# A change to a kernel

A Trainium2 kernel in raw Bass. Each change is traced through the code before it is run; then its result is given, and at the end why.

## The inputs

From the reference program:

~~~python
kernel_name = 'mk_hybrid_d1_jaxref_r8_1c411d'
~~~

The reference program's inputs, by name, type and shape:

~~~text
L0_attn_a_x: float32 [16, 256, 128]
L0_attn_a_W_q: float32 [128, 128]
L0_attn_a_W_k: float32 [128, 128]
L0_attn_a_W_v: float32 [128, 128]
L0_attn_b_qkv_w: float32 [384, 128]
L0_attn_b_qkv_b: float32 [384]
L0_attn_b_out_w: float32 [128, 128]
L0_attn_b_out_b: float32 [128]
L0_ffn_gate_w: float32 [128, 8]
L0_ffn_gate_b: float32 [8]
L0_ffn_sh_w1: float32 [128, 512]
L0_ffn_sh_b1: float32 [512]
L0_ffn_sh_w2: float32 [512, 128]
L0_ffn_sh_b2: float32 [128]
L0_ffn_ew1: float32 [8, 128, 512]
L0_ffn_eb1: float32 [8, 512]
L0_ffn_ew2: float32 [8, 512, 128]
L0_ffn_eb2: float32 [8, 128]
~~~

## The kernel

This version passes the check below. Parts that the changes do not touch are left out, as marked.

~~~python
from contextlib import ExitStack
import concourse.bass as bass
from concourse import mybir
F32 = mybir.dt.float32
F16 = mybir.dt.float16
I32 = mybir.dt.int32
ALU = mybir.AluOpType
ACT = mybir.ActivationFunctionType
AX_X = mybir.AxisListType.X
ds = bass.ds
def build(nc, x, W_q, W_k, W_v, qkv_w, qkv_b, out_w, out_b, gate_w, gate_b, sh_w1, sh_b1, sh_w2,
          sh_b2, ew1, eb1, ew2, eb2, out):
    NBATCH, SEQ, D = x.shape
    P = 128
    T = NBATCH * SEQ // P
    CB = SEQ // P
    E, _, I = ew1.shape
    NE = E + 1
    CH = I // P
    TOPK = 2
    BT = 2
    BR = BT * P
    NBLK = (TOPK * T * P + E * (BR - 1)) // BR
    LOOPED = (NBLK - 3) // 4
    REST = NBLK - 4 * LOOPED
    NT = NBLK * BT
    NS = T // BT
    AHEAD = (10, 10)
    RW = 2 * D + 2 * E
    ER = T * P + BR
# ... lines 31 to 36 stand in the diff
    PARTS = ((0, 2 * GT), (2 * GT, GT), (3 * GT, GT))
    STORES = ((0, 4), (4, 4), (8, 4), (12, 2), (14, 2))
    NEXT = ((0, 2), (2, 2), (4, 4), (8, 8), (16, 8), (24, 8))
    NHEAD, HD = 16, D // 16
    HG = NHEAD // 4
    assert (D, CB, HD) == (128, 2, 8) and REST == 3 and NS % 4 == 0 and GB == 4
    XS = 8.0
    WS = 64.0
    PS = XS * WS
    KX = 16384.0
    RND = 12582912.0
    def mid(n):
        return (n - 1) / (2.0 * n)
    MIDDLE = T * P // 2
    assert MIDDLE <= 2048
    B2 = 0
    BG = B2 + D
    BV = BG + E
    BO = BV + D
    BN = BO + D
    ctx = ExitStack()
    with ctx:
        def sb(name, shape, dt):
            return ctx.enter_context(nc.sbuf_tensor(name, shape, dt))
        def sem(name):
            return ctx.enter_context(nc.semaphore(name))
        xres = sb("xres", [P, T, D], F32)
        xn = sb("xn", [P, T, D], F32)
        hl = sb("hl", [P, T, RW], F16)
        xT = sb("xT", [P, T, 2 * P], F16)
        w1s = sb("w1s", [P, NE, 2, I], F16)
        w2s = sb("w2s", [P, E, 2, CH * D], F16)
        w2f = sb("w2f", [P, CH * D], F32)
        bt = sb("bt", [P, BN], F16)
        b1T = sb("b1T", [P, NE * CH], F32)
        b2s = sb("b2s", [P, E, D], F32)
        gws = sb("gws", [P, 2, E], F16)
        waT = sb("waT", [P, 2, 3 * D], F16)
        wbT = sb("wbT", [P, 2, 4 * D], F16)
        place16 = sb("place16", [P, 2, 2, 4 * P], F16)
        qkb = sb("qkb", [P, 2], F32)
        kxrow = sb("kxrow", [P, 1], F32)
# ... lines 79 to 122 left out
        yst = sb("yst", [P, 4, BT, D], F32)
        gy = sb("gy", [P, 4, 4, D], F32)
        didx = sb("didx", [P, 4, BT], I32)
        prob = sb("prob", [P, T, E], F32)
        slot_f = sb("slot_f", [P, TOPK, 2 * GT], F32)
# ... lines 128 to 130 left out
        bdonef = sb("bdonef", [P, NBLK], F32)
        brow = sb("brow", [P, NBLK], F32)
        brow_i = sb("brow_i", [P, NBLK], I32)
        rt = [sb(f"rt{i}", [P, T, E], F32) for i in range(3)]
        mask = [sb(f"mask{k}", [P, T, E], F32) for k in range(TOPK)]
        mask16 = sb("mask16", [P, E, T], F16)
        rs = [sb(f"rs{i}", [P, T], F32) for i in range(3)]
        topp = sb("topp", [P, TOPK, T], F32)
        wtop = sb("wtop", [P, TOPK, T], F32)
# ... lines 140 to 142 left out
        slot = sb("slot", [P, TOPK, T], F32)
        blk = sb("blk", [P, TOPK, T], F32)
        blk16 = sb("blk16", [P, T, TOPK], F16)
        row16 = sb("row16", [P, T, TOPK], F16)
        slot_i = sb("slot_i", [P, TOPK, T], I32)
        bexp = sb("bexp", [P, NBLK, E], F32)
        bexpf = sb("bexpf", [P, NBLK], F32)
        bexp_i = sb("bexp_i", [P, NBLK], I32)
        tok_i = sb("tok_i", [P, NT], I32)
        onerow = sb("onerow", [P, 2, 4, TOPK, P], F16)
        oneblk = sb("oneblk", [P, 2, 4, TOPK, NT], F16)
        ps = ctx.enter_context(nc.psum_tensor("ps", [P, 8, 512], F32))
        rows_dram = nc.dram_tensor("rows0", [T * P, 2 * D], F16, kind="Internal").ap()
        y_dram = nc.dram_tensor("ysorted0", [NT * P, D], F32, kind="Internal").ap()
        region_dram = nc.dram_tensor("rows1", [E * ER + BR, RW], F16, kind="Internal").ap()
        ytok_dram = nc.dram_tensor("ytok1", [TOPK * T * P, D], F32, kind="Internal").ap()
        erow = gy[:, :, :, :].rearrange("p v u d -> p (v u d)").bitcast(F16)[:, 0:4 * BT * RW].rearrange(
            "p (v t n) -> p v t n", v=4, t=BT)
        shifted = onerow[:, :, :, :, :].rearrange("p u c k n -> p (u c k n)").bitcast(F32)[:, 0:T * E].rearrange(
            "p (t e) -> p t e", t=T)
        bdone = onerow[:, :, :, :, :].rearrange("p u c k n -> p (u c k n)").bitcast(F32)[
            :, T * E:T * E + NBLK * E].rearrange("p (n e) -> p n e", n=NBLK)
        hl_dest = hl[:, :, :].rearrange("p t n -> p (t n)").bitcast(I32).rearrange(
            "p (t n) -> p t n", t=T)[:, :, D:D + E]
        erow_dest = gy[:, :, :, :].rearrange("p v u d -> p (v u d)").bitcast(I32)[:, 0:2 * BT * RW].rearrange(
            "p (v t n) -> p v t n", v=4, t=BT)[:, :, :, D:D + E]
# ... lines 169 to 171 left out
        chosen = rt[2][:, :, :].rearrange("p (k t) e -> p k t e", k=TOPK)
# ... lines 173 to 198 left out
        ytok = part(0, 4 * TOPK * GC * D).rearrange("p (v k c d) -> p v k c d", v=4, k=TOPK, c=GC)
# ... lines 200 to 208 left out
        for at, n, b in ((B2, D, sh_b2), (BV, D, qkv_b[2 * D:3 * D]), (BO, D, out_b), (BG, E, gate_b)):
            rows = min(P, n)
            BIASES.append((at, n, rows, col, b.rearrange("(p c) -> p c", p=rows)))
            col += n // rows
# ... lines 213 to 234 left out
            var = sem("ln_var")
            merge = sem("ln_merge")
            by_act = sem("ln_by_act")
            rstd = sem("ln_rstd")
            norm = sem("ln_norm")
            hi = sem("ln_hi")
            lo = sem("ln_lo")
            turned = sem("ln_turned")
            xT = sem("ln_xT")
            xTv = sem("ln_xTv")
            added = sem("ln_added")
        class Next:
            combined = sem("n_combined")
            stats = sem("n_stats")
            merge = sem("n_merge")
            var = sem("n_var")
            rstd = sem("n_rstd")
            norm = sem("n_norm")
            hi = sem("n_hi")
            lo = sem("n_lo")
            turned = sem("n_turned")
            xT = sem("n_xT")
        class Post:
            merge = sem("p_merge")
            var = sem("p_var")
            std = sem("p_std")
            rstd = sem("p_rstd")
            norm = sem("p_norm")
            hi = sem("p_hi")
            lo = sem("p_lo")
            added = sem("p_added")
            turned = sem("p_turned")
            xT = sem("p_xT")
            logits = sem("p_logits")
            gate = sem("p_gate")
            shifted = sem("p_shifted")
            exp = sem("p_exp")
            mask = sem("p_mask")
            rank = sem("p_rank")
            ranked = sem("p_ranked")
            slot = sem("p_slot")
            step = sem("p_step")
            summed = sem("p_summed")
            table = sem("p_table")
            padded = sem("p_padded")
            sent = sem("p_sent")
            load = [sem(f"p_load{v}") for v in range(4)]
            didx = sem("p_didx")
            y_in = [sem(f"p_y_in{v}") for v in range(4)]
        class Mix:
            qkv = sem("a_qkv")
            qv = sem("a_qv")
            ssq = sem("a_ssq")
            std = sem("a_std")
            clamped = sem("a_clamped")
            rnorm = sem("a_rnorm")
            kv = sem("a_kv")
            mean = sem("a_mean")
            qg = sem("a_qg")
            done = sem("a_done")
        class Moe:
            def __init__(self, r):
                self.ahead = AHEAD[r]
                if r == 0:
                    self.logits = sem("m0_logits")
                    self.shifted = sem("m0_shifted")
                    self.exp = sem("m0_exp")
                    self.step = sem("m0_step")
                    self.mask = sem("m0_mask")
                    self.rank = sem("m0_rank")
                    self.onehot = sem("m0_onehot")
                    self.inblk = sem("m0_inblk")
                    self.numbered = sem("m0_numbered")
                    self.index = sem("m0_index")
                    self.tok = sem("m0_tok")
                    self.rows_out = sem("m0_rows_out")
                    self.gath = [sem(f"m0_gath{u}") for u in range(4)]
                    self.ygath = [sem(f"m0_ygath{u}") for u in range(4)]
                self.up = sem(f"m{r}_up")
                self.gelu = sem(f"m{r}_gelu")
                self.hi = sem(f"m{r}_hi")
                self.split = sem(f"m{r}_split")
                self.down = sem(f"m{r}_down")
                self.y = sem(f"m{r}_y")
                self.turn = sem(f"m{r}_turn")
                self.xg = sem(f"m{r}_xg")
                self.y_out = [sem(f"m{r}_y_out{u}") for u in range(4)]
                self.half = sem(f"m{r}_half")
                self.last = sem(f"m{r}_last")
        VBATCH = (NBATCH - 7, NBATCH - 5, NBATCH - 3, NBATCH - 1)
        SBATCH = [b for b in range(NBATCH) if b not in VBATCH]
        def copied(r, b):
            if b in VBATCH:
                return Ln.xTv, len(VBATCH) * r + VBATCH.index(b) + 1
            return Ln.xT, len(SBATCH) * r + SBATCH.index(b) + 1
        moe = [Moe(r) for r in range(2)]
        class Att:
            zeroed = sem("t_zeroed")
            full = sem("t_full")
            hi = sem("t_hi")
            qk = sem("t_qk")
            band = sem("t_band")
            stack = sem("t_stack")
            v = sem("t_v")
            score = sem("t_score")
            mx = sem("t_mx")
            neghi = sem("t_neghi")
            neg = sem("t_neg")
            q2 = sem("t_q2")
            scoreT = sem("t_scoreT")
            prob = sem("t_prob")
            pv = sem("t_pv")
            oT = sem("t_oT")
            rsum = sem("t_rsum")
            attn = sem("t_attn")
            ahi = sem("t_ahi")
            alo = sem("t_alo")
            done = sem("t_done")
        AT = {"back0": 1, "turn": 2, "maxima1": 2, "QK": 4, "values": 5, "back1": 6, "Q0": 7, "Q1": 9, "attn": 9,
              "maxima0": 10, "K0": 12, "out": 12, "K1": 14}
        ORDER = tuple(AT)
        POSTS = {7: {6: ("P", 0), 11: ("P", 1)}, 8: {6: ("P", 2), 11: ("P", 3)},
                 11: {0: ("P", 4), 6: ("P", 5), 8: ("P", 6), 11: ("P", 7), 13: ("gate", 7)}, 12: {8: ("rank", 0)},
                 14: {6: ("P", 8), 8: ("P", 9), 11: ("P", 10), 12: ("P", 11), 15: ("gate", 11)}, 15: {9: ("rank", 1)}}
        VARS = {5: 0, 9: 1, 13: 2}
        STACKS = {"Q0": (0, 0), "Q1": (0, 1), "K0": (1, 0), "K1": (1, 1)}
        BANDS = {7: ("Q0", 0), 8: ("Q0", 1), 9: ("Q1", 2), 10: ("Q1", 3), 12: ("K0", 1), 13: ("K0", 0), 14: ("K1", 3),
                 15: ("K1", 2)}
        FILLS = 3
        def place(name):
            return [x for x in ORDER if x in STACKS].index(name)
        def reader(name, b):
            if isinstance(name, tuple):
                kind, n = name
                if kind == "P":
                    return (Post.xT, n + 1) if n in (0, 8) else (Post.gate, n)
                return (Post.gate if kind == "gate" else Post.ranked), n + 1
            if name in STACKS:
                return Att.stack, 4 * (b + 2) + place(name) + 1
            return {"turn": (Next.xT, b + 3), "QK": (Att.qk, b + 3), "values": (Att.v, b + 2),
                    "maxima1": (Att.q2, 2 * b + 2), "maxima0": (Att.q2, 2 * b + 3),
# ... lines 376 to 424 left out
        YB = [ps[:, 6 + u, 0:BT * D].rearrange("p (k d) -> p k d", k=BT) for u in range(2)]
# ... lines 426 to 442 left out
        def pads():
            return pad[:, :].unsqueeze(1).to_broadcast([P, BT, RW])
        def turn_of(m, n):
            return n if n < m.ahead else NBLK + n
# ... lines 447 to 449 left out
        def _(sp):
            for g in range(NG):
                sp.dma_start(batches(xrows, g), batches(xd, g)).then_inc(x_in[g], 16)
            for i, w in enumerate((W_q, W_k, W_v)):
                sp.dma_start(wnat[:, i, :], w).then_inc(wnat_in, 16)
            sp.dma_start(wnat[:, 3:6, :], qkv_w.rearrange("(m p) d -> p m d", p=P)).then_inc(wnat_in, 16)
            sp.dma_start(wnat[:, 6, :], out_w).then_inc(wnat_in, 16)
            sp.dma_start(gstage, gate_w).then_inc(wnat_in, 16)
            sp.dma_start(b1nat[0:E * CH, :], eb1.rearrange("e (c p) -> (e c) p", p=P)).then_inc(wnat_in, 16)
            sp.dma_start(b1nat[E * CH:NE * CH, :], sh_b1.rearrange("(c p) -> c p", p=P)).then_inc(wnat_in, 16)
            for at, n, rows, c, b in BIASES:
                sp.dma_start(bnat[0:rows, c:c + n // rows], b).then_inc(bias_in, 16)
            for j in range(2):
                sp.dma_start(qkb[:, j:j + 1], qkv_b[j * D:(j + 1) * D].rearrange("(p c) -> p c", p=P))\
                    .then_inc(qkb_in, 16)
            sp.dma_start(b2s[:, :, :], eb2.unsqueeze(0).to_broadcast([P, E, D])).then_inc(b2_in, 16)
            def expert(e, u, w1, w2):
                sp.dma_start(wstage[:, u, 0, :], w1).then_inc(ewt_in[u], 16)
                sp.dma_start(wstage[:, u, 1, :].rearrange("p (c d) -> p c d", c=CH), w2).then_inc(ewt_in[u], 16)
            def one(w, e):
                return w[ds(e, 1), :, :].rearrange("a p n -> (a p) n")
            def two_of(e):
                return one(ew1, e), one(ew2, e).rearrange("(c p) d -> p c d", p=P)
            for u in range(2):
                expert(u, u, *two_of(u))
            with sp.Fori(0, (E - 2) // 2) as i:
                for u in range(2):
                    sp.wait_ge(ewt_used, 2 * i + u + 1)
                    expert(0, u, *two_of(2 * i + 2 + u))
            sp.wait_ge(bias_lo, 1)
            for at, n, rows, c, b in BIASES:
                for r, half in ((0, bhi), (1, blo)):
                    sp.dma_start(bt[r:r + 1, at:at + n], half[0:rows, c:c + n // rows]).then_inc(bias_rows, 16)
            sp.wait_ge(ewt_used, E - 1)
            expert(E, 0, sh_w1, sh_w2.rearrange("(c p) d -> p c d", p=P))
            sp.wait_ge(const_made, 2)
            sp.dma_start(block_rows(E * ER), pads()).then_inc(Post.padded, 16)
            def store_rows():
                m, l = moe[0], Ln
                rows = rows_dram.rearrange("(t p) n -> p t n", p=P)
                for g in range(NG):
                    sp.wait_ge(l.lo, NG + g + 1)
                    sp.dma_start(group(rows, g), group(hl, g)[:, :, 0:2 * D]).then_inc(m.rows_out, 16)
                ys = y_dram.rearrange("(n k p) d -> p n k d", p=P, k=BT)
                def store(n, u):
                    sp.wait_ge(m.y, 2 + m.ahead + n + 1)
                    sp.dma_start(ys[:, ds(n, 1), :, :], yst[:, u:u + 1, :, :]).then_inc(m.y_out[u], 16)
                with sp.Fori(0, LOOPED) as i:
                    for u in range(4):
                        store(4 * i + u, u)
                for u in range(REST):
                    store(4 * LOOPED + u, u)
            def registers(tile, n, k, most):
                return nc.values_load_multi_w_load_instructions(
                    tile[0:1, ds(n, k)], engines=[mybir.EngineType.SP], min_val=0, max_val=most,
                    skip_runtime_bounds_check_because="VectorE kept it within 0 and that")[1]
            def load_blocks():
                sp.wait_ge(Post.table, 1)
                ends = registers(pad_i, 0, E, E * ER - BR)
                for x in range(E):
                    sp.dma_start(block_rows(ends[x]), pads()).then_inc(Post.padded, 16)
                sp.wait_ge(Post.padded, 16 * (E + 1))
                sp.wait_ge(Post.sent, 16 * TOPK * T)
                def fetch(n, v, row):
                    if not (isinstance(n, int) and n < 4):
                        sp.wait_ge(moe[1].turn, n - 3)
                        sp.wait_ge(Post.didx, n - 3)
                    sp.dma_start(erow[:, v, :, :], block_rows(row)).then_inc(Post.load[v], 16)
                rows = registers(brow_i, 0, 4, E * ER)
                for v in range(4):
                    fetch(v, v, rows[v])
                with sp.Fori(1, LOOPED) as i:
                    rows = registers(brow_i, 4 * i, 4, E * ER)
                    for v in range(4):
                        fetch(4 * i + v, v, rows[v])
                rows = registers(brow_i, 4 * LOOPED, REST, E * ER)
                for v in range(REST):
                    fetch(4 * LOOPED + v, v, rows[v])
            def load_results():
                m = moe[1]
                for u in range(4):
                    sp.wait_ge(m.y_out[u], 16 * BT * len(range(u, NBLK, 4)))
                ys = ytok_dram.rearrange("(k p t) d -> k p t d", k=TOPK, p=P)
                for f in range(NC):
                    if f >= 4:
                        sp.wait_ge(m.last, GC * (f - 3))
                    for k in range(TOPK):
                        sp.dma_start(ytok[:, f % 4, k, :, :], ys[k, :, GC * f:GC * (f + 1), :])\
                            .then_inc(Post.y_in[f % 4], 16)
            store_rows()
            load_blocks()
            load_results()
            for first, n in STORES:
                sp.wait_ge(moe[1].last, CB * (first + n))
                sp.dma_start(od[:, ds(first, n), :], xrows[:, ds(first, n), :]).then_inc(stored, 16)
            sp.wait_ge(stored, 16 * len(STORES))
        @block.gpsimd
        def _(pool):
            steps = [0]
            def link(ins):
                steps[0] += 1
                ins.then_inc(pool_step, 1)
                pool.wait_ge(pool_step, steps[0])
            pool.iota(part_i[:, 0:1], pattern=[[0, 1]], base=0, channel_multiplier=1)
            pool.iota(iota_i[:, :], pattern=[[1, P]], base=0, channel_multiplier=0)
            pool.iota(ids_i[:, :], pattern=[[P, T]], base=-MIDDLE, channel_multiplier=1)
            pool.iota(idt_i[:, :], pattern=[[1, T]], base=0, channel_multiplier=T)
            pool.iota(eb_i[:, :], pattern=[[ER, E]], base=0, channel_multiplier=0)
            pool.iota(pad_dest, pattern=[[0, E]], base=NO_ROW, channel_multiplier=0)
# ... lines 559 to 586 left out
            link(pool.tensor_tensor(iota_m[:, :], iota_m[:, :], iota_f[:, 0:E], ALU.add))
            def half(w, e, h):
                return w[:, ds(e, 1), h, :]
            def split_expert(e, u, loads):
                before = steps[0] + 4 * e
                shared = isinstance(e, int)
                pool.wait_ge(ewt_in[u], loads)
                for n, w in ((1, 0), (2, 1)):
                    o = w2f[:, :] if shared and w else wstage[:, u, w, :]
                    pool.tensor_tensor(o, wstage[:, u, w, :], cWS[:, 0:1].to_broadcast([P, I]),
                                       ALU.mult).then_inc(pool_step, 1)
                for n, w, dst in ((1, 0, w1s), (2, 1, w2s))[:1 if shared else 2]:
                    pool.wait_ge(pool_step, before + n)
                    pool.tensor_copy(half(dst, e, 0), wstage[:, u, w:w + 1, :]).then_inc(pool_step, 1)
                pool.wait_ge(pool_step, before + (3 if shared else 4))
                last = pool.tensor_tensor(half(w1s, e, 1), wstage[:, u, 0:1, :], half(w1s, e, 0), ALU.subtract)
                if not shared:
                    last = pool.tensor_tensor(half(w2s, e, 1), wstage[:, u, 1:2, :], half(w2s, e, 0), ALU.subtract)
                last.then_inc(ewt_used, 1)
            with pool.Fori(0, E // 2) as i:
                for u in range(2):
                    split_expert(2 * i + u, u, 32 * (i + 1))
            split_expert(E, 0, 32 * (E // 2 + 1))
            steps[0] += 4 * NE - 1
            pool.memset(place16[:, :, :, :], 0.0)
            link(pool.memset(vx[:, :, :, :, :], 0.0))
            pool.memset(vx[:, :, :, :, HD:HD + 1], 1.0)
            for j, halves in ((0, (0, 0, 1)), (1, (0, 1, 0))):
                for rep, h in enumerate(halves):
                    last = pool.tensor_copy(
                        place16[:, j, h, :].rearrange("p (h s) -> p h s", s=32)[:, :, rep * HD:(rep + 1) * HD],
                        ident16[:, :].rearrange("p (h d) -> p h d", d=HD))
            last.then_inc(slots_made, 1)
            def moe_rows():
                m = moe[0]
                for u in range(4):
                    pool.sem_inc(m.y_out[u], 16)
                pool.wait_ge(m.tok, 1)
                def fetch_rows(f):
                    if f >= 4:
                        pool.wait_ge(m.turn, f - 3)
                    for t in range(BT):
                        n = BT * f + t
                        pool.indirect_dma_start(grow[:, BT * (f % 4) + t, :], None, rows_dram,
                                                bass.IndirectOffsetOnAxis(ap=tok_i[:, n:n + 1], axis=0))\
                            .then_inc(m.gath[f % 4], 16)
                pool.wait_ge(m.rows_out, 16 * NG)
                for f in range(NBLK):
                    fetch_rows(f)
                for u in range(4):
                    pool.wait_ge(m.y_out[u], 16 * (len(range(u, NBLK, 4)) + 1))
            def fetch_y(f):
                for c in range(CB):
                    for k in range(TOPK):
                        t = CB * f + c
                        pool.indirect_dma_start(gy[:, f % 4, TOPK * c + k, :], None, y_dram,
                                                bass.IndirectOffsetOnAxis(ap=slot_i[:, k, t:t + 1], axis=0))\
                            .then_inc(moe[0].ygath[f % 4], 16)
            def combine(f):
                link(pool.tensor_tensor(two(xres, f), two(xres, f), two(xn, f), ALU.add))
                pool.wait_ge(moe[0].ygath[f % 4], 64 * (f // 4 + 1))
                y = gy[:, f % 4, :, :].rearrange("p (c k) d -> p c k d", k=TOPK)
                w = wtop[:, :, CB * f:CB * (f + 1)].rearrange("p k c -> p c k").unsqueeze(3)
                link(pool.tensor_tensor(y, y, w.to_broadcast([P, CB, TOPK, D]), ALU.mult))
                link(pool.tensor_tensor(y[:, :, 0, :], y[:, :, 0, :], y[:, :, 1, :], ALU.add))
                pool.tensor_tensor(two(xres, f), two(xres, f), y[:, :, 0, :], ALU.add).then_inc(Next.combined, 1)
            def root(t, n):
                link(pool.tensor_scalar(varx[:, 0:n], var[:, ds(t, n)], 1.0 / (D * XS * XS), 1e-5 / (XS * XS),
                                        ALU.mult, ALU.add))
                return pool.tensor_tensor(rstd[:, ds(t, n)], varx[:, 0:n], nhalf[:, 0:n], ALU.pow)
            def next_root(g):
                pool.wait_ge(Next.var, g + 1)
                root(*NEXT[g]).then_inc(Next.rstd, 1)
            def next_rows(g):
                first, n = NEXT[g]
                pool.wait_ge(Next.lo, g)
                next_root(g)
                pool.wait_ge(Next.rstd, g + 1)
                for j in range(n):
                    t = first + j
                    last = pool.tensor_scalar(xnb[:, j, :], xres[:, t, :], mean[:, t:t + 1], rstd[:, t:t + 1],
                                              ALU.subtract, ALU.mult)
                last.then_inc(Next.norm, 1)
                pool.wait_ge(Next.hi, g + 1)
                h = next_group(hl, g)
                pool.tensor_tensor(h[:, :, D:2 * D], xnb, h[:, :, 0:D], ALU.subtract).then_inc(Next.lo, 1)
            def post_rows(g):
                pool.wait_ge(Post.var, g + 1)
                link(root(GT * g, GT))
                for t in range(GT * g, GT * (g + 1)):
                    last = pool.tensor_scalar(xn[:, t, :], xres[:, t, :], mean[:, t:t + 1], rstd[:, t:t + 1],
                                              ALU.subtract, ALU.mult)
                last.then_inc(Post.norm, 1)
            def post_lo(g):
                pool.wait_ge(Post.hi, g + 1)
                h = group(hl, g)
                pool.tensor_tensor(h[:, :, D:2 * D], group(xn, g), h[:, :, 0:D], ALU.subtract).then_inc(Post.lo, 1)
            def over(ap, axis, n):
                shape = list(ap.shape)
                shape.insert(axis, n)
                return ap.unsqueeze(axis).to_broadcast(shape)
            def fold(out, of, op):
                link(pool.tensor_tensor(fold4[:, :, :], of[:, :, 0:4], of[:, :, 4:8], op))
                link(pool.tensor_tensor(fold2[:, :, :], fold4[:, :, 0:2], fold4[:, :, 2:4], op))
                link(pool.tensor_tensor(out, fold2[:, :, 0], fold2[:, :, 1], op))
            def sum_first():
                pool.wait_ge(Post.mask, 1)
                of, half = part_mask(0), fold4[:, :, :].rearrange("p t e -> p (t e)").rearrange("p (e t) -> p e t", e=E)
                link(pool.tensor_tensor(half, of[:, :, 0:8], of[:, :, 8:16], ALU.add))
                link(pool.tensor_tensor(half[:, :, 0:4], half[:, :, 0:4], half[:, :, 4:8], ALU.add))
                link(pool.tensor_tensor(half[:, :, 0:2], half[:, :, 0:2], half[:, :, 2:4], ALU.add))
                pool.tensor_tensor(msum[:, 0, :], half[:, :, 0], half[:, :, 1], ALU.add).then_inc(Post.summed, 1)
            def place_first():
                n = PARTS[0][1]
                pool.wait_ge(Post.ranked, 1)
                link(pool.tensor_tensor(gcnt, gcnt, over(ebase[:, :], 2, n), ALU.add))
                for k in range(TOPK):
                    last = pool.tensor_tensor(chosen[:, k, :, :], part_of(mask[k], 0),
                                              gcnt.rearrange("p e t -> p t e"), ALU.mult)
                link(last)
                for k in range(TOPK):
                    fold(slot_f[:, k, :], chosen[:, k, :, :], ALU.add)
                pool.tensor_copy(slot_i[:, :, 0:n], slot_f[:, :, :]).then_inc(Post.slot, 1)
            def post_send(first, end):
                g = first // GT
                assert (end - 1) // GT == g
                pool.wait_ge(Post.lo, g + 1)
# ... lines 714 to 719 stand in the diff
            def send_results():
                m = moe[1]
                most = pool.to_reg(TOPK * T * P - 1)
                for n in range(NBLK):
                    u = n % 4
                    pool.wait_ge(m.y, 2 + m.ahead + n + 1)
                    for t in range(BT):
                        pool.indirect_dma_start(
                            ytok_dram, bass.IndirectOffsetOnAxis(ap=didx[:, u, t:t + 1], axis=0),
                            yst[:, u, t, :], None, bounds_check=most, oob_is_err=False)\
                            .then_inc(m.y_out[u], 16)
            moe_rows()
            fetch_y(0)
            fetch_y(1)
            next_root(0)
            pool.memset(negmax, 0.0).then_inc(Att.zeroed, 1)
            pool.wait_ge(moe[0].ygath[1], 64)
            fetch_y(2)
            next_root(1)
            fetch_y(3)
            pool.wait_ge(moe[0].last, 2)
            fetch_y(4)
            next_root(2)
            pool.wait_ge(moe[0].y, 2 + NBLK + NS)
            for g in range(3, len(NEXT)):
                first = NEXT[g][0] // CB
                for f in range(first, first + GB):
                    if f == first and g > 3:
                        pool.wait_ge(Next.combined, f - 7)
                        fetch_y(f)
                    if f + 1 < first + GB:
                        if f < 7:
                            pool.wait_ge(moe[0].last, 2 * (f - 2))
                        else:
                            pool.wait_ge(Next.combined, f - 6)
                        fetch_y(f + 1)
                    combine(f)
                next_rows(g)
                if g == 4:
                    post_rows(0)
                    post_lo(0)
            post_rows(1)
            post_lo(1)
            sum_first()
            place_first()
# ... lines 765 to 773 left out
        def _(pe):
# ... lines 775 to 781 left out
            def norm_turns(r, gate):
                l, first = Ln, r * NBATCH
                def turn(b, u, g):
                    pe.wait_ge(l.lo, NG * r + g + 1)
                    for c in range(CB):
                        for h in range(2):
                            o = c * 2 * P + h * P
                            last = pe.transpose(LB[u][:, o:o + P],
                                                hl[:, 2 * b + c, h * D:(h + 1) * D], ident16[:, :])
# ... lines 791 to 811 left out
                if gate:
                    last.then_inc(moe[r - 1].logits, 1)
# ... lines 814 to 843 left out
            def post_turn(o, b):
                pe.wait_ge(Post.lo, b // GB + 1)
                for c in range(CB):
                    for h in range(2):
                        at = c * 2 * P + h * P
                        last = pe.transpose(o[:, at:at + P], hl[:, 2 * b + c, h * D:(h + 1) * D], ident16[:, :])
# ... lines 850 to 873 left out
            def moe_blocks(r):
                m = moe[r]
# ... lines 876 to 884 left out
                        o = HB[u % 2][:, c * BR:(c + 1) * BR]
                        f = slice(c * P, (c + 1) * P)
                        w = w1s[:, ds(e, 1), 0, f]
                        mm(o, w, hi, True, False)
                        mm(o, w, lo, False, False)
                        last = mm(o, w1s[:, ds(e, 1), 1, f], hi, False, True)
                    last.then_inc(m.up, 1)
                def down_routed(n, u, e):
                    pe.wait_ge(m.split, n + 1)
                    pe.wait_ge(m.y, m.ahead + n + 1)
                    for c in range(CH):
                        f = slice(c * D, (c + 1) * D)
                        whi, wlo = w2s[:, ds(e, 1), 0, f], w2s[:, ds(e, 1), 1, f]
                        for k, (h, w) in enumerate(((hhi, whi), (hlo, whi), (hhi, wlo))):
                            for t in range(BT):
                                at = c * BR + t * P
                                last = pe.matmul(YB[u % 2][:, t, :], h[:, u % 2, at:at + P], w,
                                                 start=(c, k, t) == (0, 0, 0), stop=(c, k, t) == (CH - 1, 2, BT - 1),
                                                 skip_group_check=True)
                    last.then_inc(m.down, 1)
                def up_shared(n):
                    up(turn_of(m, n), turn_of(m, n), E, two(xT, n)[:, :, 0:P], two(xT, n)[:, :, P:2 * P])
                def down_shared(n):
                    q = turn_of(m, n)
                    pe.wait_ge(m.gelu, q + 1)
                    pe.wait_ge(m.y, q + 1)
                    for c in range(CH):
                        for t in range(BT):
                            at = c * BR + t * P
                            pe.matmul(YB[q % 2][:, t, :], h32[:, q % 2, at:at + P], w2f[:, c * D:(c + 1) * D],
                                      start=(c, t) == (0, 0), stop=False, skip_group_check=True)
                    for t in range(BT):
                        last = pe.matmul(YB[q % 2][:, t, :], ones16[:, :], bt[:, B2:B2 + D],
                                         start=False, stop=t == BT - 1, skip_group_check=True)
                    last.then_inc(m.down, 1)
                def number(g, u):
                    pe.wait_ge(m.onehot, g + 1)
                    pe.wait_ge(m.numbered, g + 1)
                    for c in range(4):
                        for k in range(TOPK):
                            last = mm(IDX, onerow[:, u, c, k, :], oneblk[:, u, c, k, :], False, False)
                    last.then_inc(m.index, 1)
                pe.wait_ge(ewt_used, NE)
                def turn(n, u, i):
                    if r == 0:
                        pe.wait_ge(m.gath[u], 16 * BT * (i + 1))
                    else:
                        pe.wait_ge(Post.load[u], 16 * (i + 1))
                    for h in range(2):
                        for t in range(BT):
                            o = h * BR + t * P
                            f = slice(h * D, (h + 1) * D)
                            last = pe.transpose(TB[u % 2][:, o:o + P],
                                                grow[:, BT * u + t, f] if r == 0 else erow[:, u, t, f], ident16[:, :])
                    last.then_inc(m.turn, 1)
                def inverse_beside_shared():
                    up_shared(0)
                    up_shared(1)
                    down_shared(0)
                    rank()
                    mm(IDX, zero16[:, :], zero16[:, 0:NT], True, False)
                    for n in range(1, m.ahead):
                        if n + 1 < m.ahead:
                            up_shared(n + 1)
                        if 4 <= n < 8:
                            number(2 * n - 7, 1)
                        if n == 7:
                            mm(IDX, zero16[:, :], zero16[:, 0:NT], False, True).then_inc(m.index, 1)
                        if n == m.ahead - 1:
                            turn(0, 0, 0)
                        down_shared(n)
                        if 3 <= n < 7:
                            number(2 * n - 6, 0)
                def last_group_beside_shared():
                    g = NG - 1
                    pe.wait_ge(Post.xT, GB * g)
                    pe.wait_ge(Att.done, NBATCH)
                    up_shared(0)
                    up_shared(1)
                    for b in range(GB * g, NBATCH):
                        if b >= GB * g + 2:
                            pe.wait_ge(Post.xT, b - 1)
                        post_turn(TB[b % 2], b).then_inc(Post.turned, 1)
                    pe.wait_ge(Post.xT, NBATCH)
                    for b in range(GB * g, NBATCH):
                        last = post_logits(GATE3[:, CB * E * (b - GB * g):], b)
                    last.then_inc(Post.logits, 1)
                    down_shared(0)
                    up_shared(2)
                    up_shared(3)
                    post_rank(RANK3, 2)
# ... lines 976 to 1009 left out
                es = experts(NBLK - 3, 3)
                for u in range(3):
                    if u < 1:
                        up_routed(NBLK - 1, 2, es[2])
                    else:
                        up_shared(m.ahead + u - 1)
                    down_routed(NBLK - 3 + u, u, es[u])
# ... lines 1017 to 1020 left out
            def next_turn(b):
                pe.wait_ge(Next.lo, b + 1)
                for c in range(CB):
                    for h in range(2):
                        o = c * 2 * P + h * P
                        last = pe.transpose(TB[b][:, o:o + P], hl[:, 2 * b + c, h * D:(h + 1) * D], ident16[:, :])
# ... lines 1027 to 1032 left out
            def turn_ahead(body, b):
                o = attn_fill(body, "turn").bitcast(F16)
                pe.wait_ge(Next.lo, body.split)
                for c in range(CB):
                    for h in range(2):
                        at = c * 2 * P + h * P
                        last = pe.transpose(o[:, at:at + P],
                                            hl[:, ds(CB * b + c, 1), h * D:(h + 1) * D].rearrange("p c d -> p (c d)"),
# ... lines 1041 to 1064 left out
            def band(body, s, b):
# ... lines 1066 to 1074 left out
                n, rows = x - 2 * half, slice(32 * x, 32 * x + 32)
                on = o[:, n * SEQ:(n + 1) * SEQ]
                pe.matmul(on, place16[rows, j, 0, x * P:(x + 1) * P], qkhi[rows, j, :], start=True, stop=False)
                pe.matmul(on, place16[rows, j, 1, x * P:(x + 1) * P], qklo[rows, j, :], start=False, stop=True)\
# ... lines 1079 to 1241 left out
            pe.wait_ge(moe[0].y, 2 + NBLK + NS)
# ... lines 1243 to 1245 left out
        def _(act):
# ... lines 1247 to 1250 left out
            def norm(r):
# ... lines 1252 to 1258 left out
                def hi(g):
# ... lines 1260 to 1263 left out
                    act.activation(group(hl, g)[:, :, 0:D], group(xn, g), ACT.Copy, scale=XS).then_inc(l.hi, 1)
# ... lines 1265 to 1315 left out
            def post_hi(g):
                act.wait_ge(Post.norm, g + 1)
                act.activation(group(hl, g)[:, :, 0:D], group(xn, g), ACT.Copy).then_inc(Post.hi, 1)
# ... lines 1319 to 1330 left out
            def moe_blocks(r):
                m = moe[r]
# ... lines 1333 to 1344 left out
                def gelu_shared(n):
                    q = turn_of(m, n)
                    if m.ahead <= n < m.ahead + 2:
                        act.wait_ge(m.split, NBLK - 1 + n - m.ahead)
# ... lines 1349 to 1404 left out
                gelu_routed(NBLK - 1, 2, experts(NBLK - 1, 1)[0])
                for n in range(m.ahead, NS):
                    gelu_shared(n)
            def next_hi(g):
                act.wait_ge(Next.norm, g + 1)
                act.activation(next_group(hl, g)[:, :, 0:D], xnb[:, 0:NEXT[g][1], :], ACT.Copy).then_inc(Next.hi, 1)
# ... lines 1411 to 1535 left out
        def _(dve):
# ... lines 1537 to 1557 left out
            def norm(r):
# ... lines 1559 to 1579 left out
                def lo(g):
                    dve.wait_ge(l.hi, NG * r + g + 1)
                    h = group(hl, g)
# ... lines 1583 to 1658 left out
            class Route:
# ... lines 1660 to 1734 left out
                def placed(p, counts):
# ... lines 1736 to 1740 left out
                    for k in range(TOPK):
# ... lines 1742 to 1746 left out
                def table():
# ... lines 1748 to 1754 left out
                    link(dve.tensor_tensor(bexp[:, :, :], over(e8[2][:, :], 1, NBLK), over(iota_f[:, 0:NBLK], 2, E),
                                           ALU.is_le))
                    dve.tensor_reduce(bexpf[:, :], bexp[:, :, :], AX_X, ALU.add)
                    link(dve.tensor_tensor(bdone[:, :, :], bexp[:, :, :], over(e8[4][:, :], 1, NBLK), ALU.mult))
                    link(dve.tensor_reduce(bdonef[:, :], bdone[:, :, :], AX_X, ALU.add))
                    dve.tensor_scalar(bexp_i[:, :], bexpf[:, :], float(E - 1), None, ALU.min)
                    link(dve.tensor_tensor(brow[:, :], iota_f[:, 0:NBLK], bdonef[:, :], ALU.subtract))
# ... lines 1762 to 1764 left out
                def weights(first, last):
                    link, ts = Route.link, slice(PARTS[first][0], sum(PARTS[last]))
                    dve.wait_ge(Post.exp, last + 1)
                    for k in range(TOPK):
# ... lines 1769 to 1774 left out
                    link(dve.tensor_tensor(wtop[:, :, ts], topp[:, :, ts], over(rs[0][:, ts], 1, TOPK), ALU.mult))
# ... lines 1776 to 1795 left out
            def post_last():
# ... lines 1797 to 1805 left out
                h = group(hl, g)
                dve.tensor_tensor(h[:, :, D:2 * D], group(xn, g), h[:, :, 0:D], ALU.subtract).then_inc(Post.lo, 1)
                post_add(g)
            def shared_result(r, n):
                m = moe[r]
# ... lines 1811 to 1816 left out
            def moe_blocks(r):
                m = moe[r]
# ... lines 1819 to 1826 left out
                def route_all():
# ... lines 1828 to 1833 left out
                    for k in range(TOPK):
# ... lines 1835 to 1861 left out
                    for k in range(TOPK):
# ... lines 1863 to 1876 left out
                def wide(ap, g, n):
                    return ap[:, ds(4 * g, 4), :].unsqueeze(3).to_broadcast([P, 4, TOPK, n])
                def columns(n):
                    return iota16[:, 0:n].unsqueeze(1).unsqueeze(1).to_broadcast([P, 4, TOPK, n])
# ... lines 1881 to 1887 left out
                def invert():
# ... lines 1889 to 1893 left out
                    link(dve.tensor_tensor(bexp[:, :, :], over(e8[1][:, :], 1, NBLK), over(iota_f[:, 0:NBLK], 2, E),
# ... lines 1895 to 1922 left out
                def result_routed(n, u, i, e):
# ... lines 1924 to 1926 left out
                    dve.scalar_tensor_tensor(yst[:, u, :, :], YB[u % 2], 1.0 / PS,
                                             b2s[:, ds(e, 1), :].to_broadcast([P, BT, D]), ALU.mult, ALU.add)\
                        .then_inc(m.y, 1)
                def destination(n, u, i, e):
                    dve.wait_ge(Post.load[u], 16 * (i + 1))
                    if not (isinstance(i, int) and i == 0):
                        dve.wait_ge(m.y_out[u], 16 * BT * i)
                    dve.tensor_copy(didx[:, u, :], erow_dest[:, u, :, ds(e, 1)].rearrange("p t a -> p (t a)"))\
                        .then_inc(Post.didx, 1)
                def weigh_all():
# ... lines 1937 to 1939 left out
                    link(dve.tensor_tensor(topp[:, :, :], topp[:, :, :], over(rs[1][:, :], 1, TOPK), ALU.mult))
# ... lines 1941 to 1943 left out
                    link(dve.tensor_tensor(wtop[:, :, :], topp[:, :, :], over(rs[2][:, :], 1, TOPK), ALU.mult))
                def gathered():
# ... lines 1946 to 1955 left out
                    for u in range(REST):
                        n = 4 * LOOPED + u
                        result_routed(n, u, LOOPED, es[u])
                        if n + 2 < NBLK:
                            split(n + 2, u % 2)
                def scattered():
# ... lines 1962 to 1976 left out
                    for u in range(REST):
# ... lines 1978 to 1981 left out
                        if n + 2 < NBLK:
# ... lines 1983 to 1987 left out
                def combine_loaded(f):
                    dve.wait_ge(Post.y_in[f % 4], 16 * TOPK * (f // 4 + 1))
                    for k in range(TOPK):
# ... lines 1991 to 2005 left out
                else:
# ... lines 2007 to 2010 left out
                    for f in range(NC):
                        if f == 0:
                            dve.wait_ge(m.y, 2 + NBLK + m.ahead)
                        if f == m.ahead // 2:
                            dve.wait_ge(m.y, 2 + NBLK + NS)
# ... lines 2016 to 2018 left out
            def add_norm(h):
                ts = slice(2 * CB * h, 2 * CB * (h + 1))
                dve.wait_ge(moe[0].y, 2 + moe[0].ahead)
                dve.tensor_tensor(xres[:, ts, :], xres[:, ts, :], xn[:, ts, :], ALU.add).then_inc(Ln.added, 1)
            def next_stats(g):
                t, n = NEXT[g]
                dve.wait_ge(moe[0].last, t + n)
# ... lines 2026 to 2047 left out
            def combine_gathered(f):
                m = moe[0]
                if f == 0:
                    dve.wait_ge(m.y, 2 + NBLK + m.ahead)
                dve.wait_ge(Ln.added, f // 2 + 1)
                dve.wait_ge(m.ygath[f % 4], 64 * (f // 4 + 1))
                for k in range(TOPK):
# ... lines 2055 to 2068 left out
            def next_lo(g):
                dve.wait_ge(Next.hi, g + 1)
                h = next_group(hl, g)
# ... lines 2072 to 2265 left out
~~~

## The check

Each version is built for the chip and then run in the instruction-level simulator with its race detector on. The run must end, and the outputs must be finite and agree with the reference within bounds. A version can fail by a data race, a semaphore race, a deadlock, NaN or inf, wrong values, a read of memory that it has not written, or a refusal by the build. The simulator fills memory that was never written with NaN and refuses most reads of bytes that still belong to an earlier tile.

## Change 1, to the kernel above

~~~diff
--- before.py
+++ after.py
@@ -31,6 +31,7 @@
     NO_ROW = 1 << 20
     FAR = 1e30
     GC = 4
+    SENDS = 4
     NC = T // GC
     NG = 4
     GT, GB = T // NG, NBATCH // NG
@@ -714,6 +715,9 @@
                 pool.wait_ge(Post.slot, max(g, 1))
                 for t in range(first, end):
                     for k in range(TOPK):
+                        under_way = TOPK * t + k
+                        if under_way >= SENDS:
+                            pool.wait_ge(Post.sent, 16 * (under_way - SENDS + 1))
                         pool.indirect_dma_start(
                             region_dram, bass.IndirectOffsetOnAxis(ap=slot_i[:, k, t:t + 1], axis=0),
                             hl[:, t, :], None).then_inc(Post.sent, 16)
~~~

### Trace

1. The diff has two hunks.
 - Hunk 1 adds the Python constant `SENDS = 4`. No buffer, bank or tile is allocated.
 - Hunk 2, in `post_send`, adds `under_way = TOPK * t + k` and, from `under_way >= SENDS`, `pool.wait_ge(Post.sent, 16 * (under_way - SENDS + 1))` on the Pool queue before each indirect scatter from `hl[:, t, :]` into `region_dram`. The semaphore touched is `Post.sent`.

2. Hunk 1: does `SENDS` clash with another name? `STORES`, `STACKS` and `NEXT` are distinct from it, and no printed line uses `SENDS` otherwise. This is closed by the names themselves.

3. Sizes. `NEXT` covers 32 tiles and `STORES` covers 16 batches with `CB = 2`, so T = 32 and GT = 8. With TOPK = 2 there are 64 scatters, numbered 0 to 63. The reader on SP waits `Post.sent, 16 * TOPK * T` = 1024, the full count.

4. Values by hand.
 - t = 0, k = 0 and 1, then t = 1, k = 0 and 1: numbers 0 to 3, no wait.
 - t = 2, k = 0: number 4, wait for 16.
 - t = 2, k = 1: number 5, wait for 32.
 - t = 16, k = 0: number 32, wait for 16 * 29 = 464.
 - t = 31, k = 1: number 63, wait for 16 * 60 = 960.

 All operands are Python integers, so the wait is an ordinary immediate one.

5. Can the new wait starve? Before number n, the scatters 0 to n-1 are already issued if tiles go in ascending order, so up to 16n can arrive and the wait asks for 16(n-3). At n = 4 that is 64 available against 16 asked. The ordering of the calls lies in lines 765 to 773, which are left out. With ascending calls, which the `first, end` ranges by group suggest, no cycle arises. Nothing a scatter needs in order to complete is issued by Pool after the wait. Deadlock closes on that arithmetic.

6. Data and operands: does the diff move an access? The scatter's source, offset and destination are unchanged, and the waits on `Post.lo` and `Post.slot` stay above the loop. The `slot_i` writer, for the first part `pool.tensor_copy(slot_i[:, :, 0:n], ...).then_inc(Post.slot, 1)`, is covered as before. A wait only delays, so no new overlap on `hl` or `region_dram` comes from these lines. No out-of-bounds index is added.

7. What does the new wait prove? At number 4, the four scatters 0 to 3 may all be in flight, each adding 16 to the one `Post.sent`. The wait for 16 is meant as "scatter 0 has landed". The Trainium skill's page on DMA says a DMA runs on up to 16 engines that finish independently, each posting its own +1, and that two DMAs in flight sharing a semaphore let `sem >= 16·(k+1)` pass before DMA k has landed.

8. Does a queue order rescue this? All 64 come from Pool on one queue. The same page says later descriptors may finish writing before earlier ones within a queue, and nothing orders DMAs across the 16 engines. So 16 can be reached by scatter 0 alone, or by four increments from each of 0 to 3. Different increments can meet the wait.

9. Middle and last trips. At number 32 the wait is for 464 = 16 * 29, while 32 scatters have been issued, for a possible 512. Which 464 of those arrived is open. At number 63 the wait is for 960 with 1008 possible. So 60 of the 64 scatters carry an ambiguous threshold.

10. Neighbouring practice in the printed code. Loads in rotation use one semaphore per slot: `Post.load[v]`, `Post.y_in[f % 4]`, `m.gath[f % 4]`. Their waits ask for every increment issued into that slot, such as `16 * TOPK * (f // 4 + 1)`. SP's waits on `Post.padded` and the original one on `Post.sent` ask for the whole total, which only one set of increments can meet. The new wait is a partial threshold on a shared semaphore, unlike these.

11. Consequence on values: nothing is overwritten on the strength of the partial wait, and the reader still demands 1024. The numbers therefore should stay right, and the exposure is the synchronisation itself.

12. Forecast: the first fault met is a semaphore race at scatter 4, where `Post.sent >= 16` can be met by increments of any of four unordered DMAs. It arises on the first trip that waits. The remaining doubt is whether the detector treats scatters of one Pool queue as ordered. Deadlock and wrong values rank well below.

Verdict before the run: it fails with a semaphore race (chance of passing: 23 in 100).

### Result

The version failed with a semaphore race.

~~~text
SemaphoreRace: Pool (I-1258) waits for semaphore $167 p_sent >= 16, which can be met by Pool (I-1231) (incremented it to 16) and also by Pool (I-1240) (incremented it to 64): on hardware the wait may pass after either.
~~~

## Trying a fix

Steps 7 and 8 found this: I-1231 bringing `p_sent` to 16 and I-1240 bringing it to 64 are two of scatters 0 to 3, and I-1258 is the wait at scatter 4. A repair must wait for every increment issued; doing so once per four scatters needs no new semaphore.

~~~diff
--- before.py
+++ after.py
@@ -717,6 +717,6 @@
                     for k in range(TOPK):
                         under_way = TOPK * t + k
-                        if under_way >= SENDS:
-                            pool.wait_ge(Post.sent, 16 * (under_way - SENDS + 1))
+                        if under_way >= SENDS and under_way % SENDS == 0:
+                            pool.wait_ge(Post.sent, 16 * under_way)
                         pool.indirect_dma_start(
                             region_dram, bass.IndirectOffsetOnAxis(ap=slot_i[:, k, t:t + 1], axis=0),
~~~

At scatter 4 the wait asks for 64, all that scatters 0 to 3 can give; at 60 it asks for 960. Later increments are issued after the wait, so none can stand in. At most four scatters stay under way, though in batches instead of a rolling window. SP still waits for 1024. The main risk is the left-out calls: if their tiles do not ascend, a wait could starve or become ambiguous, which seems unlikely. Chance of passing: 92 in 100.

The patched version passed the check.

The run confirms that the patched version passes, though not on a chip. The patch cures the race but adds more order than a limit of four needs: scatter 4 waits for scatters 1 to 3 as well as 0, so the rolling window is given up. "A repair must wait for every increment issued" holds only for one shared semaphore; one per slot, waited for as `Post.load[v]` is, would also show which scatter landed. Ascending calls were a guess at left-out lines.

## Why change 1 failed

The deciding rule is that a wait on a semaphore shared by DMAs in flight shows which DMAs landed only when each increment that it does not count is ordered after the wait or after the increments that it counts; scatters 1 to 3 are ordered after neither at scatter 4. The Trainium skill's DMA page gives the mechanism. Before the change the full total of 1024 on SP was the only printed wait on `Post.sent`. By the printed code a chip's data would not be harmed, since nothing is overwritten on the strength of the partial wait.

The trace in hindsight. The forecast was right, by the right cause; steps 7 and 8 decided it. The first result settles step 12's doubt: the detector does not take scatters of one Pool queue as completing in order. Step 5's ruling against deadlock rested on the call order in left-out lines, and the patched version, whose waits ask for the full count under that order, ran to its end. Step 11's view that values stay right was not tested on the failing version, though the printed code supports it.

To carry over. When a throttle is added to DMAs that share one completion semaphore, check that each increment a wait does not count is ordered after that wait or after the increments it counts; otherwise the count does not identify which DMA landed, even on a single queue.
